# A change to a kernel

A Trainium2 kernel in raw Bass. Each change is traced through the code before it is run; then its result is given, and at the end why.

## The inputs

The reference program's inputs, by name, type and shape:

~~~text
x: float32 [4, 512, 512]
ctx_512: float32 [4, 512, 128]
L0_xattn_q_norm_w: float32 [512]
L0_xattn_k_norm_w: float32 [128]
L0_xattn_w_out: float32 [512, 512]
L0_ffn_W_router: float32 [512, 8]
L0_ffn_W_gate: float32 [512, 1376]
L0_ffn_W_up: float32 [512, 1376]
L0_ffn_W_down: float32 [1376, 512]
L0_ffn_sA_gate: float32 [512, 8]
L0_ffn_sB_gate: float32 [8, 1376]
L0_ffn_sA_up: float32 [512, 8]
L0_ffn_sB_up: float32 [8, 1376]
L0_ffn_sA_down: float32 [1376, 8]
L0_ffn_sB_down: float32 [8, 512]
L0_ffn_A_gate: float32 [8, 512, 8]
L0_ffn_B_gate: float32 [8, 8, 1376]
L0_ffn_A_up: float32 [8, 512, 8]
L0_ffn_B_up: float32 [8, 8, 1376]
L0_ffn_A_down: float32 [8, 1376, 8]
L0_ffn_B_down: float32 [8, 8, 512]
L0_ffn_expert_bias: float32 [8]
L1_xattn_W_k: float32 [128, 128]
L1_xattn_b_k: float32 [128]
L1_xattn_ln_gamma: float32 [512]
L1_xattn_ln_beta: float32 [512]
L1_ffn_router_w: float32 [64, 512]
L1_ffn_w_gate: float32 [64, 512, 192]
L1_ffn_w_up: float32 [64, 512, 192]
L1_ffn_w_down: float32 [64, 192, 512]
~~~

## The kernel

This version passes the check below. Parts that the changes do not touch are left out, as marked.

~~~python
import concourse.bass as bass
from concourse import mybir
F32 = mybir.dt.float32
F32R = mybir.dt.float32r
BF16 = mybir.dt.bfloat16
U32 = mybir.dt.uint32
U16 = mybir.dt.uint16
ALU = mybir.AluOpType
ACT = mybir.ActivationFunctionType
AX = mybir.AxisListType.X
P = 128
B, T, C = 4, 512, 512
NT = T // P
KC = C // P
H, G = 16, 4
HPG = H // G
HD = C // H
CKV = G * HD
# ... lines 19 to 35 left out
EDOWN, EREST = KC * 2 * F1, KC * 2 * F1 + C
ECOLS = EREST + CH
NTOK = B * T
SB, GE = 8, 8
SA = CAP // SB
# ... lines 41 to 46 stand in the diff
GATE_BANK, UP_BANK = {1: 4}, {1: 5}
ROWS = NTOK + P
HROW = C + E1
ABSENT = -3.0e38
EPS_LN, EPS_RMS, EPS_SIM = 1e-5, 1e-5, 1e-6
class Chain:
# ... lines 53 to 58 left out
    def post(self, instruction):
        self.n += 1
        instruction.then_inc(self.sem, 1)
        return self.n
    def need(self, n):
        self.engine.wait_ge(self.sem, self.base + n)
    def end(self):
        assert self.n == self.per, (self.sem, self.n, self.per)
def build(nc, x, ctx_in, w, out, hx, acc):
# ... lines 68 to 79 left out
    PS = nc.alloc_psum_tensor("PS", [P, 8 * 512], F32)
    def bank(i, a=0, b=512, parts=P):
        return PS[0:parts, i * 512 + a:i * 512 + b]
# ... lines 83 to 90 left out
    before = sb("before", [P, P], BF16)
# ... lines 92 to 102 left out
    wq_bc = sb("wq_bc", [P, C])
    wkn_bc = sb("wkn_bc", [P, CKV])
    cq = sb("cq", [P, NT, HD])
    sq = sb("sq", [P, NT, HD])
    ck = sb("ck", [P, NT, HD])
    sk = sb("sk", [P, NT, HD])
# ... lines 109 to 130 left out
    XIN = sb("XIN", [P, NT, C])
    CTX = sb("CTX", [P, NT, CKV])
# ... lines 133 to 141 left out
    XN = sb("XN", [P, NT, C])
# ... lines 143 to 145 left out
    FST6 = sb("FST6", [P, 2 * NT, 6])
    FMV = sb("FMV", [P, 2 * NT, 2])
    fvar, finv = sb("fvar", [P, 2 * NT]), sb("finv", [P, 2 * NT])
    fshift, fsquare = sb("fshift", [P, NT]), sb("fsquare", [P, NT])
    fscale = finv[:, NT:2 * NT]
# ... lines 151 to 225 left out
    assert place["at"] <= tables_base
    place["at"] = xtf_base
    wo_raw = sb("wo_raw", [P, KC, C])
    assert place["at"] <= attention_end
    place["at"] = tail_base + HROW * 4
    ac_raw = sb("ac_raw", [P, KC, PJ])
# ... lines 232 to 237 stand in the diff
        WE += [sb(f"WE{len(WE) + i}", [P, ECOLS]) for i in range(n)]
    xg_base = place["at"]
    XG = [sb(f"XG{s}", [P, HROW]) for s in range(NX)]
    HMT = [sb(f"HMT{s}", [P, 2, P]) for s in range(2)]
    assert place["at"] <= xtf_base
    place["at"] = xg_base
    HIGH4 = [sb(f"HIGH4_{t}", [P, E1 // GE, SA * GE], BF16) for t in range(NT)]
    LOW4 = [[sb(f"LOW4_{i}_{t}", [P, E1 // GE, SB * GE], BF16) for t in range(NT)] for i in range(3)]
# ... lines 246 to 258 left out
    def cols(g, width, at=0, n=None):
        n = width if n is None else n
        return slice(g * width + at, g * width + at + n) if isinstance(g, int) else bass.ds(g * width + at, n)
    def span(e, n):
        return slice(e * n, (e + 1) * n) if isinstance(e, int) else bass.ds(e * n, n)
    def row(g):
        return slice(g, g + 1) if isinstance(g, int) else bass.ds(g, 1)
    def rows(ap, n):
# ... lines 267 to 273 stand in the diff
             "xn_ready xT_ps xT_hi xT_lo pj_ps sig_ready lg_ready lx_ps lx_hi lx_lo wxT_ps wxT_sb "
             "wg_hi wg_lo wd_hi wd_lo gate_ps up_ps sil_ready hid_ready hh_ready hl_ready dn_ps ha_ps "
             "ld_ready ld_hi ld_lo ffn_ps x2_ready "
             "qv_ready xT3_ps xT3_sb o1_ps o1_sb sim_ps y_ready e_ready x3_step x3_ready "
             "xn4_ready xT4_ps xT4_sb lgt_ps lgt_max lgt_exp mk_ready pos_ps pos_taken high_ready low_ready tile_ps "
             "pair_out low_01 own_ready list_ps "
             "rw_sum shift_ready cov_ps cov_sb gam_ready gates_ready hx_stored out_stored dve_step  g_dve g_pool").split()
    S = {n: sem(n) for n in names}
    w_loaded = [sem("w_loaded0"), sem("w_loaded1")]
    M = {n: sem("m_" + n) for n in ("idx xgt_ps xgt_sb gu_ps sil wc hm_twice hm hmt_ps hmt_sb y_ps y_sb added".split())}
# ... lines 284 to 290 left out
    tables_loaded, setup_loaded, setup_dve, setup_act, pool_parts = (sem(n) for n in (
        "tables_loaded", "setup_loaded", "setup_dve", "setup_act", "pool_parts"))
    TURNING = [(ident, w["ident"]), (identb, w["identb"]), (mask_qk, w["mask_qk"])]
    TABLES_LOADED = 16 * (len(TURNING) + 6)
# ... lines 295 to 303 left out
    def alone(engine, name):
        engine.sem_inc(S["alone_" + name], 1)
# ... lines 306 to 354 left out
    class Ring:
# ... lines 356 to 359 left out
        def bank(self, *unit):
            return self.banks[self.at[unit] % len(self.banks)]
        def count(self, at, by):
            return sum(unit[-1] == by for unit in self.order[:at + 1])
        def turn(self, engine, *unit):
            engine.wait_ge(S["ring_ps"], 1 + self.base["ring_ps"] + self.at[unit] + 1)
# ... lines 366 to 396 left out
    with nc.Block() as block:
        @block.sync
        def _(sp):
            def load_batch(b):
# ... lines 401 to 412 stand in the diff
                sp.dma_start(dst[(slice(None),) * len(src.shape)], src).then_inc(setup_loaded, 16)
            sp.dma_start(bk_col[:, :], w["bk"].rearrange("(p a) -> p a", a=1)).then_inc(setup_loaded, 16)
            for dst, src, n in ((gam, w["gamma"], T), (bet, w["beta"], T), (ebias, w["ebias"], E0)):
                sp.dma_start(dst[:, :], bcast(src, n)).then_inc(setup_loaded, 16)
            sp.wait_ge(setup_dve, 1)
            sp.dma_start(hx[NTOK:ROWS, :], ZR[:, :]).then_inc(S["hx_stored"], 16)
            sp.dma_start(out[NTOK:ROWS, :], ZR[:, 0:C]).then_inc(S["out_stored"], 16)
            for t in range(ROWS // P):
                sp.dma_start(acc[t * P:(t + 1) * P, :], ZR[:, 0:C]).then_inc(acc_zeroed, 16)
            sp.wait_ge(acc_zeroed, 16 * (ROWS // P))
            alone(sp, "sp")
            for dst, src in LISTS:
                sp.dma_start(dst[(slice(None),) * len(src.shape)], src).then_inc(lists_loaded, 16)
            def load_expert(e, s):
                sp.dma_start(WE[s][:, :], w["we"][span(e, P), :]).then_inc(expert_loaded[s], 16)
            def feed(b):
                last = b == B - 1
                sp.wait_ge(S["pv_ps"], 1 + G * (b + 1))
# ... lines 431 to 433 left out
                if not last:
                    sp.wait_ge(S["x1_ready"], 1 + NT * (b + 1))
                    sp.wait_ge(S["ctxT_ps"], 1 + b + 1)
                    alone(sp, "sp")
                    load_batch(b + 1)
                def load_w(f, slot):
                    sp.wait_ge(S["wg_hi"], 1 + b * NF + f - 1)
                    sp.wait_ge(S["wg_lo"], 1 + b * NF + f - 1)
                    sp.wait_ge(S["wd_hi"], 1 + b * NF + f - 1)
# ... lines 443 to 445 left out
                for f in range(2, NF):
# ... lines 447 to 451 left out
                    if last and f == NF - 1:
                        sp.wait_ge(S["tile_ps"], 1 + NT * (B - 1))
                        sp.dma_start(SPREAD[:, :, :], w["spread"]).then_inc(spread_loaded, 16)
                if last:
                    sp.wait_ge(S["ffn_ps"], 1 + NT * B)
# ... lines 457 to 462 left out
                sp.dma_start(rows(out[span(b, T), :], NT), X[:, :, :]).then_inc(S["out_stored"], 16)
            def store_rows(b):
                sp.wait_ge(S["gates_ready"], 1 + b + 1)
                alone(sp, "sp")
                sp.dma_start(rows(hx[span(b, T), :], NT), HN[:, :, :]).then_inc(S["hx_stored"], 16)
# ... lines 468 to 471 left out
            sp.wait_ge(S["xn_ready"], 1 + NT * B + 2)
            alone(sp, "sp")
            sp.dma_start(rows(hidden_rows, NT)[:, 0:2, :], HN[:, 0:2, 0:C]).then_inc(S["hx_stored"], 16)
            sp.wait_ge(pool_parts, 3 + 2)
            alone(sp, "sp")
            sp.dma_start(rows(hidden_rows, NT)[:, 2:NT, :], HN[:, 2:NT, 0:C]).then_inc(S["hx_stored"], 16)
            sp.wait_ge(S["gates_ready"], 1 + B)
            alone(sp, "sp")
            sp.dma_start(rows(gate_cols, NT), HN[:, :, C:HROW]).then_inc(S["hx_stored"], 16)
            def reload(e, s, r):
                sp.wait_ge(M["y_ps"], 1 + e + 1 - NW)
                alone(sp, "sp")
                sp.wait_ge(expert_loaded[s], 16 * r)
                alone(sp, "sp")
                load_expert(e, s)
            experts(sp, reload, NW, E1)
# ... lines 488 to 500 stand in the diff
                pool.wait_ge(S["qab_ready"], 1 + NT * (fb - 1) + t + 1)
                if not isinstance(t, int):
                    alone(pool, "pool")
                pool.tensor_tensor(QR[:, row(t), :], qab[0].unsqueeze(1), qab[1].unsqueeze(1), ALU.add).then_inc(S["q_ready"], 1)
            gstep = Chain(pool, S["g_pool"], POOL_G)
            def stack_keys(gi, g):
# ... lines 507 to 509 left out
                alone(pool, "pool")
# ... lines 511 to 527 left out
            def first_group(fb):
                pool.wait_ge(S["q_ready"], 1 + NT * (fb + 1))
                pool.wait_ge(S["k_ready"], 1 + fb + 1)
# ... lines 531 to 533 left out
            def power(b, n, t0=0, t1=NT):
                pool.wait_ge(S["norm_in"], 1 + NORMS * b + n)
                dst = sm[5 if n == 3 else 1]
                pool.tensor_tensor(dst[:, t0:t1], sm[0][:, t0:t1], mhalf[:, t0:t1], ALU.pow).then_inc(S["norm_out"], 1)
# ... lines 538 to 541 left out
            def divide_y(b, t0, t1):
                pool.wait_ge(S["e_ready"], 1 + NT * b + t1)
                alone(pool, "pool")
                x3step(pool.tensor_tensor(sm[2][:, t0:t1], ssum[:, t0:t1], minus_one[:, t0:t1], ALU.pow))
            def x3(t):
                x3step(pool.tensor_scalar(Y[:, t, :], Y[:, t, :], sm[2][:, t:t + 1], None, ALU.mult))
                pool.tensor_tensor(X[:, t, :], Y[:, t, :], X[:, t, :], ALU.add).then_inc(S["x3_ready"], 1)
# ... lines 549 to 556 left out
            def ffn(b):
                last = b == B - 1
                def hidden(f, slot):
                    pool.wait_ge(S["hid_ready"], 1 + b * NF + f + 1)
                    pool.wait_ge(S["dn_ps"], 1 + b * NF + f - 1)
# ... lines 562 to 569 left out
                pool.wait_ge(S["dn_ps"], 1 + b * NF)
                hid_split(0)
                hidden_tail(0, 0)
                pool.wait_ge(S["kv_ps"], 1 + b + 1)
# ... lines 574 to 590 left out
            pool.wait_ge(S["stack_T"], 1 + 5)
# ... lines 592 to 605 left out
            for b in range(B - 1):
# ... lines 607 to 611 left out
                pool.wait_ge(S["stack_T"], 1 + 5 * (a + 1))
# ... lines 613 to 635 left out
            pool.wait_ge(S["hx_stored"], 16 * B)
            pool.wait_ge(S["shift_ready"], 1 + 2 * B + 2)
            for t in (2, 3):
                pool.tensor_scalar(HN[:, t, 0:C], X[:, t, :], sm[1][:, t:t + 1], sm[4][:, t:t + 1], ALU.mult,
                                   ALU.add).then_inc(pool_parts, 1)
# ... lines 641 to 648 left out
            def scatter(e, s, r):
# ... lines 650 to 652 left out
                pool.sem_inc(M["added"], 1)
# ... lines 654 to 663 left out
            pool.wait_ge(S["hx_stored"], 16 * (B + 3))
# ... lines 665 to 673 left out
            pool.wait_ge(S["out_stored"], 16 * (B + 1))
# ... lines 675 to 678 left out
            alone(pool, "pool")
# ... lines 680 to 683 left out
                pool.wait_ge(scattered[parity], 16 * (E1 // 2))
            pool.dma_start(out[0:NTOK, :].rearrange("(a f) c -> a (f c)", f=NT),
                           acc[0:NTOK, :].rearrange("(a f) c -> a (f c)", f=NT),
                           accum_op=ALU.add, max_dma_last_dim=8192).then_inc(combined, 16)
# ... lines 688 to 693 stand in the diff
            def first_stacks():
                act.wait_ge(S["f_dve"], FIRST["scaled"])
                for t in range(NT):
                    query_rows(t, 0, P)
                act.wait_ge(S["f_dve"], FIRST["keys"])
# ... lines 699 to 714 left out
            def first_group(fb):
                for item, bk in enumerate(FIRST_STACKS):
                    act.wait_ge(S["stack_T"], 1 + 5 * fb + item + 1)
                    act.activation(([KST] + QST)[item][:, :], bank(bk), ACT.Copy).then_inc(S["stack_sb_a"], 1)
            def exps(a, g, i):
# ... lines 720 to 722 left out
                for n in range(n0, n0 + nh):
                    c0, c = at + (n - n0) * width, t * HPG + n
                    act.activation(prob(t, n), PS[:, c0:c0 + (t + 1) * P], ACT.Exp, bias=NM[:, c:c + 1],
                                   accum_out=SSUM[:, c:c + 1]).then_inc(S["p_ready"], 1)
            def attention(a, turns, b):
                tail = b is not None
                def turned(g, t, n0, nh=1):
                    turns.turn(act, "P", g, t, n0, nh)
                    src = bank(turns.bank("P", g, t, n0, nh), 0, nh * (t + 1) * P)
                    src = src.rearrange("p (n j q) -> p n j q", n=nh, q=P) if t == 1 else src.rearrange(
                        "p (j q) -> p j q", q=P)
                    act.activation(prob_T(t, n0, nh), src, ACT.Copy).then_inc(S["ring_a"], 1)
                def stack(g, item, dst):
                    turns.turn(act, "stack", g, item)
                    act.activation(dst[:, :], bank(turns.bank("stack", g, item)), ACT.Copy).then_inc(S["ring_a"], 1)
                def normed_T(name, t):
                    turns.turn(act, name, t)
                    act.activation(XTF[:, :, t * P:(t + 1) * P], bank(turns.bank(name, t)).rearrange(
                        "p (k q) -> p k q", k=KC), ACT.Copy).then_inc(S["ring_a"], 1)
                def exp_y(t):
                    act.wait_ge(S["y_ready"], 1 + NT * b + t + 1)
                    act.activation(Y[:, t, :], Y[:, t, :], ACT.Exp, bias=nmx[:, t:t + 1],
                                   accum_out=ssum[:, t:t + 1]).then_inc(S["e_ready"], 1)
                def unload(g):
                    act.wait_ge(S["pv_ps"], 1 + a * G + g + 1)
                    act.wait_ge(S["o_ready"], 1 + a * G + g)
                    act.activation(UN[:, :], bank(6), ACT.Copy).then_inc(S["out_sb"], 1)
                def output_high():
                    act.wait_ge(S["o_ready"], 1 + G * (a + 1))
                    act.activation(OTH[:, G - 1, :], OT[:, (G - 1) % 2, :], ACT.Copy).then_inc(S["oT_last_hi"], 1)
# ... lines 753 to 827 left out
            def ffn(b):
                N0, N1 = NF // 2 + 1, NF // 2
                def wg_hi(f, slot, loads):
# ... lines 831 to 834 left out
                def wd_hi(slot):
# ... lines 836 to 864 left out
                def chunk(f, slot, next_loads):
# ... lines 866 to 871 left out
                    if f > 1:
                        act.wait_ge(S["dn_ps"], 1 + b * NF + f - 1)
# ... lines 874 to 876 left out
                for h in range(2):
                    act.wait_ge(S["lx_ps"], 1 + 2 * b + h + 1)
                    act.activation(LX1[0:RE, h, :], bank(6 + h, parts=RE), ACT.Copy).then_inc(S["lx_hi"], 1)
                    act.activation(LX2[:, h, :], bank(6 + h, parts=LRS), ACT.Copy).then_inc(S["lx_hi"], 1)
                act.wait_ge(S["wxT_ps"], 1 + b + 1)
                act.activation(WXT[:, :], bank(3, parts=LR), ACT.Copy).then_inc(S["wxT_sb"], 1)
# ... lines 883 to 889 left out
                act.activation(LDH[:, :], LD[:, :], ACT.Copy).then_inc(S["ld_hi"], 1)
            def last_tail(b):
                for t in range(NT):
                    act.wait_ge(S["xT3_ps"], 1 + t + 1)
                    act.activation(XTF[:, :, t * P:(t + 1) * P], bank(t).rearrange("p (k q) -> p k q", k=KC),
                                   ACT.Copy).then_inc(S["xT3_sb"], 1)
                for half in range(2):
                    act.wait_ge(S["o1_ps"], 1 + half + 1)
                    act.activation(OT1[:, half * 2 * P:(half + 1) * 2 * P], bank(4 + half, 0, 2 * P), ACT.Copy,
                                   scale=float(C) ** -0.5).then_inc(S["o1_sb"], 1)
                def exp_y(t):
                    act.wait_ge(S["y_ready"], 1 + NT * b + t + 1)
                    act.activation(Y[:, t, :], Y[:, t, :], ACT.Exp, bias=nmx[:, t:t + 1],
                                   accum_out=ssum[:, t:t + 1]).then_inc(S["e_ready"], 1)
                def turned(t):
                    act.wait_ge(S["xT4_ps"], 1 + NT * b + t + 1)
                    act.activation(XTF[:, :, t * P:(t + 1) * P], bank(t).rearrange("p (k q) -> p k q", k=KC),
                                   ACT.Copy).then_inc(S["xT4_sb"], 1)
# ... lines 908 to 915 left out
            def last_rows(b):
# ... lines 917 to 922 left out
                act.wait_ge(S["hx_stored"], 16 * (b + 1))
                act.wait_ge(S["shift_ready"], 1 + 2 * B + 2)
                for t in range(2):
                    act.activation(HN[:, t, 0:C], X[:, t, :], ACT.Identity, bias=sm[4][:, t:t + 1],
                                   scale=sm[1][:, t:t + 1]).then_inc(S["xn_ready"], 1)
                low_tile(0)
                for t in range(NT):
                    act.activation(UR[:, t, :], bank(4 + t, 0, E1), ACT.Exp, bias=nmx[:, t:t + 1],
                                   scale=sm[1][:, t:t + 1], accum_out=ssum[:, t:t + 1]).then_inc(S["lgt_exp"], 1)
# ... lines 932 to 973 left out
        def _(dve):
            step = Chain(dve, S["dve_step"], None)
            gstep = Chain(dve, S["g_dve"], DVE_G)
            fstep = Chain(dve, S["f_dve"], KSTEPS["f_dve"])
            def sig(instruction, name, value):
                instruction.then_inc(S[name], 1)
# ... lines 980 to 1011 stand in the diff
                return ap.rearrange("p (h d) -> p h d", d=HD)[:, :, a:z]
            def front_q(fb, t, qab=(QA, QB)):
                sc, mn = fscale[:, t:t + 1], FMV[:, NT + t, 0:1]
                def turned(dst, a0, a1, table, b0, b1):
                    return dve.scalar_tensor_tensor(out=heads(dst, b0, b1), in0=heads(XW, a0, a1), scalar=sc,
                                                    in1=table[:, t, b0:b1].unsqueeze(1).broadcast_to([P, H, b1 - b0]),
                                                    op0=ALU.mult, op1=ALU.mult)
                fstep(dve.scalar_tensor_tensor(out=XW, in0=XIN[:, t, :], scalar=mn, in1=wq_bc[:, :], op0=ALU.subtract,
                                               op1=ALU.mult))
                fstep(turned(qab[0], 0, HD, cq, 0, HD))
                fstep(turned(qab[1], ROT, HD, sq, 0, ROT))
                sig(turned(qab[1], 0, ROT, sq, ROT, HD), "qab_ready", NT * (fb - 1) + t + 1)
            def front_k(fb):
# ... lines 1025 to 1031 left out
                fstep(dve.tensor_tensor(per_row, per_row, wkn_bc[:, :].unsqueeze(1).broadcast_to([P, NT, CKV]), ALU.mult))
                fstep(turned(QA, 0, HD, ck, 0, HD))
                fstep(turned(QB, ROT, HD, sk, 0, ROT))
                fstep(turned(QB, 0, ROT, sk, ROT, HD))
                sig(dve.tensor_tensor(KR[:, :, :].rearrange("p t c -> p (t c)"), QA, QB, ALU.add), "k_ready", fb + 1)
            setup = Chain(dve, setup_dve, None)
            setup(dve.memset(ZR[:, :], 0.0))
            setup(dve.memset(zrow[:, :], 0.0))
            setup(dve.memset(mhalf[:, :], -0.5))
            setup(dve.memset(one[:, :], 1.0))
# ... lines 1042 to 1048 stand in the diff
                    return ap.rearrange("p t (g d) -> p t g d", d=HD)[:, :, :, a:z]
                def turned(dst, a0, a1, table, b0, b1):
                    return dve.tensor_tensor(parts(dst, b0, b1), parts(raw, a0, a1), per_tile(table, b0, b1, n), ALU.mult)
                fstep(dve.tensor_tensor(raw, CTX[:, :, c0:c1], finv[:, 0:NT].unsqueeze(2).broadcast_to([P, NT, c1 - c0]),
# ... lines 1053 to 1058 stand in the diff
            first = [sp.rearrange("p (t c) -> p t c", t=NT) for sp in (XW, QA, QB)]
            def first_turned(dst, a0, a1, table, b0, b1):
                def parts(ap, a, z):
                    return ap.rearrange("p t (h d) -> p t h d", d=HD)[:, :, :, a:z]
                return dve.tensor_tensor(parts(dst, b0, b1), parts(first[0], a0, a1), per_tile(table, b0, b1, HPG),
                                         ALU.mult)
            def first_query(g, part):
                sl = first_columns(g)
                if part == 0:
                    fstep(dve.tensor_tensor(first[0], X[:, :, sl], wq_bc[:, sl].unsqueeze(1).broadcast_to([P, NT, P]),
                                            ALU.mult))
                    fstep.post(first_turned(first[1], 0, HD, cq, 0, HD))
                else:
                    fstep.post(first_turned(first[2], ROT, HD, sq, 0, ROT))
                    fstep(first_turned(first[2], 0, ROT, sq, ROT, HD))
                    sig(dve.tensor_tensor(QR[:, :, sl], first[1], first[2], ALU.add), "q_ready", g + 1)
# ... lines 1075 to 1078 left out
                                  ks[:, :, :, 0, :], ALU.subtract).then_inc(S["stack_ready"], 1)
            def low_query(n):
                dve.wait_ge(setup_act, KEYS_HIGH + NT + n + 1)
                qs = QS[n][:, :, :].rearrange("p t (s r d) -> p t s r d", r=2, s=2)
                dve.tensor_tensor(qs[:, :, 1, :, :], QR[:, :, cols(0, P, n * HD, HD)].unsqueeze(2).broadcast_to(
# ... lines 1084 to 1096 stand in the diff
            low_keys()
            first_query(0, 1)
            for n in range(HPG):
                low_query(n)
            sig(first_keys(HD, CKV, (XW, QA, QB)), "k_ready", 1)
# ... lines 1102 to 1104 left out
            def variances(b, n, eps, t0=0, t1=NT):
                sig(dve.tensor_scalar(sm[0][:, t0:t1], MV[:, t0:t1, 1], eps, None, ALU.add), "norm_in", NORMS * b + n)
# ... lines 1107 to 1116 left out
            def x2(b, t):
                n = ranks_order(b).index(t) + 1
                dve.wait_ge(S["ffn_ps"], 1 + NT * b + n)
                dve.tensor_tensor(X[:, t, :], bank(4 + t), X[:, t, :], ALU.add).then_inc(S["x2_ready"], 1)
# ... lines 1121 to 1138 left out
            def divide_y(b, t0, t1):
                dve.wait_ge(S["e_ready"], 1 + NT * b + t1)
                step(dve.reciprocal(sm[2][:, t0:t1], ssum[:, t0:t1]))
            def x3(t):
                dve.scalar_tensor_tensor(out=X[:, t, :], in0=Y[:, t, :], scalar=sm[2][:, t:t + 1],
                                         in1=X[:, t, :], op0=ALU.mult, op1=ALU.add).then_inc(S["x3_ready"], 1)
# ... lines 1145 to 1147 left out
            def attention(a, turns, b):
# ... lines 1149 to 1154 left out
                def maximum(g, i):
                    gi = a * G + g
                    t, n0, nh, at, width = MAX_UNITS[i]
                    dve.wait_ge(S["s_ps"], 1 + MU * gi + i + 1)
                    src = PS[:, at:at + nh * width].rearrange("p (n k) -> p n k", n=nh)[:, :, 0:(t + 1) * P]
                    dve.tensor_reduce(NM[:, t * HPG + n0:t * HPG + n0 + nh], src, AX, ALU.max,
                                      negate=True).then_inc(S["s_max"], 1)
                def turned(g, t, n0, nh=1):
                    turns.turn(dve, "P", g, t, n0, nh)
                    src = bank(turns.bank("P", g, t, n0, nh), 0, nh * (t + 1) * P)
                    src = src.rearrange("p (n j q) -> p n j q", n=nh, q=P) if t == 1 else src.rearrange(
                        "p (j q) -> p j q", q=P)
                    dve.tensor_copy(prob_T(t, n0, nh), src).then_inc(S["ring_d"], 1)
                def stack(g, item, dst):
                    turns.turn(dve, "stack", g, item)
                    dve.tensor_copy(dst[:, :], bank(turns.bank("stack", g, item))).then_inc(S["ring_d"], 1)
                def divisors(g):
                    dve.wait_ge(S["p_ready"], 1 + GP * (a * G + g + 1))
# ... lines 1173 to 1177 left out
                def normalise(g):
# ... lines 1179 to 1183 left out
                    dve.wait_ge(S["out_sb"], 1 + a * G + g + 1)
# ... lines 1185 to 1353 left out
                dve.wait_ge(S["tile_ps"], 1 + NT * b + 2 * q + 2)
# ... lines 1355 to 1374 left out
                dve.wait_ge(S["tile_ps"], 1 + NT * B)
# ... lines 1376 to 1533 left out
            def last_tail(b):
# ... lines 1535 to 1547 left out
                dve.wait_ge(S["sim_ps"], 1 + 3)
                similarity_variances(b, bank(5, 0, NT), step)
                similarity_scales(b)
                def y(t):
                    dve.wait_ge(S["sim_ps"], 1 + 4 + t)
# ... lines 1553 to 1558 left out
                def top(t):
                    dve.wait_ge(S["lgt_ps"], 1 + b + t + 1)
# ... lines 1561 to 1609 left out
                dve.wait_ge(S["lgt_exp"], 1 + b + NT)
# ... lines 1611 to 1615 left out
                dve.wait_ge(S["hx_stored"], 16 * (b + 1))
# ... lines 1617 to 1647 left out
            def expert(e, s, r):
                expert_T(e - 1, (s - 1) % 2)
                dve.wait_ge(gathered[s], 16 * (r + 1))
                gated(e, s, r)
            experts(dve, expert, 1, E1)
# ... lines 1653 to 1658 stand in the diff
                return pe.matmul(dst, a[1], b_[0], start=False, stop=last, **kw)
            def masks(at, nh, width, c):
                per = min(nh, 512 // width)
                for n in range(0, nh, per):
# ... lines 1663 to 1666 left out
            def scores(gi, i):
# ... lines 1668 to 1673 left out
                masks(at, nh, width, t * P).then_inc(S["s_ps"], 1)
            def ranks_out(b, t):
                sl = slice(t * P, (t + 1) * P)
                three(bank(4 + t), (LDH[:, sl], LDL[:, sl]), (bdH[:, :], bdL[:, :]), False, True,
                      skip_group_check=True).then_inc(S["ffn_ps"], 1)
            def keep_clock(bk, n):
                for _ in range(n):
                    pe.matmul(bank(bk).rearrange("p (r k) -> p r k", k=P), identb[:, :],
                              mask_qk[:, :].unsqueeze(1).broadcast_to([P, NT, P]), start=True, stop=True)
            def first_group(fb):
                b = fb - 1
                def stack(item):
                    pe.wait_ge(S["stack_ready"], 1 + 5 * G * fb + item + 1)
                    for t in range(NT):
                        mm = pe.transpose(bank(FIRST_STACKS[item], t * P, (t + 1) * P), ([KS] + QS)[item][:, t, :],
# ... lines 1689 to 1694 stand in the diff
                stack(2)
                if fb > 0:
                    pe.wait_ge(S["ld_ready"], 1 + b + 1)
                stack(3)
                if fb > 0:
                    pe.wait_ge(S["ld_lo"], 1 + b + 1)
                    ranks_out(b, RANKS[0])
                pe.wait_ge(S["stack_sb_a"], 1 + 5 * fb + 3)
# ... lines 1703 to 1706 left out
                pe.wait_ge(S["stack_sb_a"], 1 + 5 * fb + 5)
# ... lines 1708 to 1711 left out
            def attention(a, turns, b):
                tail = b is not None
                def scores_next(g, i):
                    before = (g, i - 2) if i >= 2 else (g - 1, i + 4)
                    pe.wait_ge(S["p_ready"], 1 + GP * (a * G + before[0]) + UNIT_PROBS[before[1]])
# ... lines 1717 to 1719 left out
                def turn(g, t, n0, nh=1):
                    first = {3: 0, 2: 4, 1: 8, 0: 12}[t]
                    pe.wait_ge(S["p_ready"], 1 + GP * (a * G + g) + first + n0 + nh)
                    turns.free(pe, "P", g, t, n0, nh)
                    bk = turns.bank("P", g, t, n0, nh)
# ... lines 1725 to 1728 left out
                    mm.then_inc(S["ring_ps"], 1)
                def stack(g, item):
                    pe.wait_ge(S["stack_ready"], 1 + 5 * (a * G + g) + item + 1)
                    turns.free(pe, "stack", g, item)
                    bk = turns.bank("stack", g, item)
                    for t in range(NT):
                        mm = pe.transpose(bank(bk, t * P, (t + 1) * P), ([KS] + QS)[item][:, t, :], ident[:, :])
                    mm.then_inc(S["ring_ps"], 1)
                def times_v(g):
                    turns.all_out(pe, [unit[:-1] for unit in turns.order if unit[0:2] == ("P", g)])
                    pe.wait_ge(S["out_sb"], 1 + a * G + g)
# ... lines 1740 to 1745 left out
                    mm.then_inc(S["pv_ps"], 1)
                def inverse(g):
                    pe.wait_ge(S["sums_inv"], 1 + a * G + g + 1)
                    turns.free(pe, "inverse", g)
                    bk = turns.bank("inverse", g)
# ... lines 1751 to 1753 left out
                    mm.then_inc(S["ring_ps"], 1)
                def normed_T(t):
                    pe.wait_ge(S["xn4_ready"], 1 + NT * b + t + 1)
                    if t == 0:
                        pe.wait_ge(S["out_sb"], 1 + (a + 1) * G)
                    if t == 3:
                        pe.wait_ge(S["xT4_sb"], 1 + NT * b + 1)
# ... lines 1761 to 1763 left out
                    mm.then_inc(S["xT4_ps"], 1)
                def keys_out():
# ... lines 1766 to 1770 left out
                    mm.then_inc(S["ring_ps"], 1)
                def similarity(t):
                    pe.wait_ge(S["gam_ready"], 1 + b + 1)
                    turns.free(pe, "sim", t)
                    pe.matmul(bank(turns.bank("sim", t)), OT1[:, t * P:(t + 1) * P], KVT[:, :], start=True,
                              stop=True).then_inc(S["ring_ps"], 1)
                def spread():
                    turns.out(pe, "o1")
                    pe.wait_ge(S["cov_sb"], 1 + b + 1)
                    turns.free(pe, "var")
                    pe.matmul(bank(turns.bank("var")), COV[:, :], OT1[:, :], start=True,
                              stop=True).then_inc(S["ring_ps"], 1)
                def spread_rows():
                    turns.out(pe, "var")
                    turns.free(pe, "vrow")
                    bk = turns.bank("vrow")
# ... lines 1787 to 1789 left out
                    mm.then_inc(S["ring_ps"], 1)
                def row_T(t):
                    pe.wait_ge(S["x2_ready"], 1 + NT * b + RANKS.index(t) + 1)
                    turns.free(pe, "xT3", t)
                    bk = turns.bank("xT3", t)
                    for k in range(KC):
                        mm = pe.transpose(bank(bk, k * P, (k + 1) * P), X[:, t, k * P:(k + 1) * P], ident[:, :])
                    mm.then_inc(S["ring_ps"], 1)
                def logits():
                    pe.wait_ge(S["xT4_sb"], 1 + NT * (b + 1))
# ... lines 1800 to 1940 left out
                        one_hots(3, HIGH[t % 2], LOW[t % 2], t % 2 == 0, t % 2 == 1).then_inc(S["tile_ps"], 1)
# ... lines 1942 to 1952 left out
                    one_hots(0, HIGH4[t], LOW4[2][t], False, t == NT - 1).then_inc(S["tile_ps"], 1)
# ... lines 1954 to 1960 left out
            def ffn(b):
# ... lines 1962 to 1989 left out
                def weights(f, slot, h, k0=0, k1=KC):
                    hi, lo = WHI[slot], WLO[slot]
                    for k in range(k0, k1):
                        c0 = k * 2 * P + h * P
                        three(half_bank(f, h), (hi[:, c0:c0 + P], lo[:, c0:c0 + P]), (XTH[:, k, :], XTL[:, k, :]),
                              k == 0, False)
                def lora(f, slot, h):
                    c0 = WB1 + h * P
# ... lines 1998 to 2008 left out
                def down_first():
# ... lines 2010 to 2031 left out
                    mm.then_inc(S["dn_ps"], 1)
                def down(f, slot):
# ... lines 2034 to 2042 left out
                    mm.then_inc(S["dn_ps"], 1)
                pe.wait_ge(S["cov_sb"], 1 + b + 1)
# ... lines 2045 to 2050 left out
                for h in range(2):
                    for t in range(NT):
                        mm = pe.transpose(bank(6 + h, t * P, (t + 1) * P, parts=LRS), LG[:, t, h, :], ident[:, :])
                    mm.then_inc(S["lx_ps"], 1)
                for t in range(NT):
                    mm = pe.transpose(bank(3, t * P, (t + 1) * P, parts=LR), WX[:, t, 0:LR], ident[:, :])
                mm.then_inc(S["wxT_ps"], 1)
# ... lines 2058 to 2078 left out
                three(bank(2, parts=LR), (hi[:, WAD:WAD + LR], lo[:, WAD:WAD + LR]), (HH[slot][:, :], HL[slot][:, :]),
                      False, True, skip_group_check=True).then_inc(S["ha_ps"], 1)
# ... lines 2081 to 2084 left out
                mm.then_inc(S["dn_ps"], 1)
            def last_tail(b):
# ... lines 2087 to 2097 left out
                for half in range(2):
                    pe.wait_ge(S["xT3_sb"], 1 + 2 * half + 2)
# ... lines 2100 to 2102 left out
                    mm.then_inc(S["o1_ps"], 1)
                for half in range(2):
                    pe.wait_ge(S["o1_sb"], 1 + half + 1)
                    pe.matmul(bank(6 + half, 0, 2 * P), COV[:, :], OT1[:, half * 2 * P:(half + 1) * 2 * P], start=True,
                              stop=True).then_inc(S["sim_ps"], 1)
                def similarity(t):
                    pe.matmul(bank(t), OT1[:, t * P:(t + 1) * P], KVT[:, :], start=True,
                              stop=True).then_inc(S["sim_ps"], 1)
                def logits(t):
                    pe.wait_ge(S["xT4_sb"], 1 + NT * b + t + 1)
# ... lines 2113 to 2115 left out
                    mm.then_inc(S["lgt_ps"], 1)
# ... lines 2117 to 2120 left out
                mm.then_inc(S["sim_ps"], 1)
# ... lines 2122 to 2124 left out
                keep_clock(6, 10)
                row_T(0, "x3_ready", "xT4_ps")
                keep_clock(6, 2)
                logits(0)
                row_T(1, "x3_ready", "xT4_ps")
                keep_clock(6, 1)
                row_T(2, "x3_ready", "xT4_ps")
                logits(1)
                row_T(3, "x3_ready", "xT4_ps")
# ... lines 2134 to 2141 stand in the diff
                ffn(b)
                first_group(b + 1)
                attention(b + 1, ring(b + 1), b)
            ffn(B - 1)
            last_tail(B - 1)
# ... lines 2147 to 2185 left out
                expert_in(e, s, r, lambda: expert_T(e - 1, (s - 1) % NW))
                if not last:
                    gathered_T(e + 1, (s + 1) % NW, r + (s + 1) // NW)
                expert_out(e - 1, (s - 1) % NW, r if s else r - 1)
# ... lines 2190 to 2198 stand in the diff
    c = {}
    c["ident"] = np.eye(P, dtype=np.float32)
    bf = mybir.dt.np(BF16)
    c["identb"] = np.eye(P).astype(bf)
# ... lines 2203 to 2220 left out
    c["cos_q"], c["sin_q"], c["cos_k"], c["sin_k"] = tiled(cos * scale), tiled(sin * scale), tiled(cos), tiled(sin)
# ... lines 2222 to 2279 left out
~~~

## The check

Each version is built for the chip and then run in the instruction-level simulator with its race detector on. The run must end, and the outputs must be finite and agree with the reference within bounds. A version can fail by a data race, a semaphore race, a deadlock, NaN or inf, wrong values, a read of memory that it has not written, or a refusal by the build. The simulator fills memory that was never written with NaN and refuses most reads of bytes that still belong to an earlier tile.

## Change 1, to the kernel above

~~~diff
--- before.py
+++ after.py
@@ -41,6 +41,11 @@
 NW = NX = 12
 NY = 6
 AHEAD = 8
+FILL = (38, 6)
+BY_ACT = set("stack_sb_a p_ready ring_a e_ready out_sb oT_last_hi xT4_sb lgt_exp ctxT_sb kv_act kv_row wg_hi wd_hi xn_ready "
+             "xT_hi cov_sb sig_ready sil_ready lx_hi wxT_sb ld_hi xT3_sb o1_sb".split())
+BY_PE = set("s_ps ffn_ps stack_T ring_ps pv_ps xT3_ps xT4_ps lgt_ps rw_sum ctxT_ps kvT_ps op_ps kv_ps pos_ps tile_ps list_ps "
+            "xT_ps pj_ps cov_ps gate_ps up_ps dn_ps lx_ps wxT_ps ha_ps o1_ps sim_ps".split())
 FAR = 1024.0
 NORMS = 5
 TURNED_BANK = (6, 7, 4, 5)
@@ -232,6 +237,7 @@
     bd_raw = sb("bd_raw", [LR, C])
     assert place["at"] <= tail_base + NT * HROW * 4
     ZR = HN[:, 0, :]
+    ZB = ZR.bitcast(BF16)
     WE = []
     for base, n in ((tables_base, 4), (xin_base, 1), (qr_base, 1), (region, NW - 6)):
         place["at"] = base
@@ -267,7 +273,7 @@
         return ap.rearrange("(t p) c -> p t c", p=P)
     def bcast(ap, n):
         return ap.rearrange("(a n) -> a n", a=1).broadcast_to([P, n])
-    names = ("x_loaded ctx_loaded f_in f_out f_dve alone_dve alone_pool alone_sp "
+    names = ("x_loaded x_first ctx_loaded f_in f_out f_dve alone_dve alone_pool alone_sp "
              "qab_ready q_ready k_ready norm_in norm_out ctxT_ps ctxT_sb kvT_ps kv_ps kv_act kv_row "
              "stack_ready stack_T stack_sb_a s_ps s_max p_ready ring_ps ring_a ring_d pv_ps out_sb sums_inv o_ready "
              "oT_hi oT_lo oT_last_hi oT_last_lo op_ps x1_ready "
@@ -401,12 +407,16 @@
                 ctx_rows, x_rows = ((ap[b * T:(b + 1) * T, :] if isinstance(b, int) else ap[bass.ds(b * T, T), :])
                                     for ap in (ctx_in, x))
                 sp.dma_start(CTX[:, :, :], rows(ctx_rows, NT)).then_inc(S["ctx_loaded"], 16)
-                sp.dma_start(XIN[:, :, :], rows(x_rows, NT)).then_inc(S["x_loaded"], 16)
+                if b == 0:
+                    sp.dma_start(XIN[:, 0:2, :], rows(x_rows, NT)[:, 0:2, :]).then_inc(S["x_first"], 16)
+                    sp.dma_start(XIN[:, 2:NT, :], rows(x_rows, NT)[:, 2:NT, :]).then_inc(S["x_loaded"], 16)
+                else:
+                    sp.dma_start(XIN[:, :, :], rows(x_rows, NT)).then_inc(S["x_loaded"], 16)
             load_batch(0)
-            for dst, src in ((cq, w["cos_q"]), (sq, w["sin_q"]), (ck, w["cos_k"]), (sk, w["sin_k"])):
+            sp.dma_start(wkn_bc[:, :], bcast(w["wkn"], CKV)).then_inc(tables_loaded, 16)
+            for dst, src in ((ck, w["cos_k"]), (sk, w["sin_k"]), (cq, w["cos_q"]), (sq, w["sin_q"])):
                 sp.dma_start(dst[:, :, :], src).then_inc(tables_loaded, 16)
-            for dst, src, n in ((wq_bc, w["wq"], C), (wkn_bc, w["wkn"], CKV)):
-                sp.dma_start(dst[:, :], bcast(src, n)).then_inc(tables_loaded, 16)
+            sp.dma_start(wq_bc[:, :], bcast(w["wq"], C)).then_inc(tables_loaded, 16)
             for dst, src in TURNING:
                 sp.dma_start(dst[:, :], src).then_inc(tables_loaded, 16)
             for dst, src in CONSTANTS:
@@ -488,13 +498,13 @@
         @block.gpsimd
         def _(pool):
             for name in S:
-                if name not in BY_DMA:
+                if name not in BY_DMA | BY_ACT | BY_PE:
                     pool.sem_inc(S[name], 1)
             for name in M:
                 pool.sem_inc(M[name], 1)
             def front_power(fb, n):
                 pool.wait_ge(S["f_in"], 1 + 2 * fb + n)
-                part = slice(NT, 2 * NT) if n == 1 else slice(0, NT)
+                part = slice(0, NT) if n == 1 else slice(NT, 2 * NT)
                 ins = pool.tensor_tensor(finv[:, part], fvar[:, part], mhalf[:, part], ALU.pow)
                 ins.then_inc(S["f_out"], 1)
             def front_q(fb, t, qab=(QA, QB)):
@@ -688,6 +698,8 @@
             pool.wait_ge(combined, 16)
         @block.scalar
         def _(act):
+            for name in sorted(BY_ACT):
+                act.sem_inc(S[name], 1)
             def query_rows(t, c0, c1):
                 act.activation(X[:, t, c0:c1], XIN[:, t, c0:c1], ACT.Identity, bias=fshift[:, t:t + 1],
                                scale=fscale[:, t:t + 1]).then_inc(setup_act, 1)
@@ -980,32 +992,29 @@
                 dve.wait_ge(S[name], 1 + value)
             def front_norms(fb):
                 fstep.base, fstep.n = front_base(fb) if fb else 0, 0
+                def statistics(i0, i1):
+                    alone(dve, "dve")
+                    for i in range(i0, i1):
+                        n = fstep.post(dve.bn_stats(FST6[:, i, :], CTX[:, i, :] if i < NT else XIN[:, i - NT, :]))
+                    return n
+                def aggregates(i0, n):
+                    fstep.need(n)
+                    alone(dve, "dve")
+                    for i in range(i0, i0 + NT):
+                        n = fstep.post(dve.bn_aggr(FMV[:, i, :], FST6[:, i, :]))
+                    fstep.need(n)
                 dve.wait_ge(S["ctx_loaded"], 16 * (fb + 1))
-                alone(dve, "dve")
-                for i in range(2 * NT):
-                    if i == NT:
-                        dve.wait_ge(S["x_loaded"], 16 * (fb + 1))
-                        alone(dve, "dve")
-                    ins = dve.bn_stats(FST6[:, i, :], CTX[:, i, :] if i < NT else XIN[:, i - NT, :])
-                    if i < 2 * NT - 1:
-                        ins.then_inc(S["f_dve"], 1)
-                        fstep.n += 1
-                    else:
-                        fstep(ins)
-                for i in (*range(NT, 2 * NT), *range(NT)):
-                    alone(dve, "dve")
-                    ins = dve.bn_aggr(FMV[:, i, :], FST6[:, i, :])
-                    if i % NT < NT - 1:
-                        ins.then_inc(S["f_dve"], 1)
-                        fstep.n += 1
-                        continue
-                    fstep(ins)
-                    if i >= NT:
-                        sig(dve.tensor_scalar(fvar[:, NT:2 * NT], FMV[:, NT:2 * NT, 1], 1.0 + EPS_RMS, EPS_LN * EPS_RMS,
-                                              ALU.mult, ALU.add), "f_in", 2 * fb + 1)
+                aggregates(0, statistics(0, NT))
                 fstep(dve.tensor_tensor(fsquare[:, :], FMV[:, 0:NT, 0], FMV[:, 0:NT, 0], ALU.mult))
                 fstep(dve.tensor_tensor(fsquare[:, :], fsquare[:, :], FMV[:, 0:NT, 1], ALU.add))
-                sig(dve.tensor_scalar(fvar[:, 0:NT], fsquare[:, :], EPS_RMS, None, ALU.add), "f_in", 2 * fb + 2)
+                sig(dve.tensor_scalar(fvar[:, 0:NT], fsquare[:, :], EPS_RMS, None, ALU.add), "f_in", 2 * fb + 1)
+                if fb == 0:
+                    dve.wait_ge(S["x_first"], 16)
+                    statistics(NT, NT + 2)
+                dve.wait_ge(S["x_loaded"], 16 * (fb + 1))
+                aggregates(NT, statistics(NT + 2 if fb == 0 else NT, 2 * NT))
+                sig(dve.tensor_scalar(fvar[:, NT:2 * NT], FMV[:, NT:2 * NT, 1], 1.0 + EPS_RMS, EPS_LN * EPS_RMS,
+                                      ALU.mult, ALU.add), "f_in", 2 * fb + 2)
             def front_scales(fb):
                 dve.wait_ge(S["f_out"], 1 + 2 * fb + 2)
             def heads(ap, a, z):
@@ -1042,7 +1051,7 @@
             setup(dve.memset(minus_one[:, :], -1.0))
             def per_tile(table, b0, b1, n):
                 return table[:, :, b0:b1].unsqueeze(2).broadcast_to([P, NT, n, b1 - b0])
-            def first_keys(c0, c1, spare):
+            def first_keys(c0, c1, spare, between=lambda: None):
                 n, width = (c1 - c0) // HD, NT * (c1 - c0)
                 raw, ka, kb = (sp[:, 0:width].rearrange("p (t c) -> p t c", t=NT) for sp in spare)
                 def parts(ap, a, z):
@@ -1053,6 +1062,7 @@
                                         ALU.mult))
                 fstep(dve.tensor_tensor(raw, raw, wkn_bc[:, c0:c1].unsqueeze(1).broadcast_to([P, NT, c1 - c0]), ALU.mult))
                 fstep.post(turned(ka, 0, HD, ck, 0, HD))
+                between()
                 fstep.post(turned(kb, ROT, HD, sk, 0, ROT))
                 fstep(turned(kb, 0, ROT, sk, ROT, HD))
                 return dve.tensor_tensor(KR[:, :, c0:c1], ka, kb, ALU.add)
@@ -1084,13 +1094,14 @@
                     [P, NT, 2, HD]), qs[:, :, 0, :, :], ALU.subtract).then_inc(S["stack_ready"], 1)
             front_norms(0)
             setup.need(setup.n)
+            def row_shifts():
+                front_scales(0)
+                fstep(dve.scalar_tensor_tensor(out=fshift[:, :], in0=FMV[:, NT:2 * NT, 0], scalar=-1.0, in1=fscale,
+                                               op0=ALU.mult, op1=ALU.mult))
+                assert fstep.n == FIRST["scaled"], fstep.n
+            dve.wait_ge(tables_loaded, TABLES_LOADED)
             dve.wait_ge(S["f_out"], 1 + 1)
-            fstep(dve.scalar_tensor_tensor(out=fshift[:, :], in0=FMV[:, NT:2 * NT, 0], scalar=-1.0, in1=fscale,
-                                           op0=ALU.mult, op1=ALU.mult))
-            assert fstep.n == FIRST["scaled"], fstep.n
-            dve.wait_ge(tables_loaded, TABLES_LOADED)
-            front_scales(0)
-            fstep(first_keys(0, HD, [XN[:, 3, i * P:(i + 1) * P] for i in range(3)]))
+            fstep(first_keys(0, HD, [XN[:, 3, i * P:(i + 1) * P] for i in range(3)], row_shifts))
             assert fstep.n == FIRST["keys"], fstep.n
             dve.wait_ge(setup_act, QUERY_ROWS)
             first_query(0, 0)
@@ -1653,6 +1664,8 @@
             expert_T(E1 - 1, 1)
         @block.tensor
         def _(pe):
+            for name in sorted(BY_PE):
+                pe.sem_inc(S[name], 1)
             def three(dst, a, b_, first, last, **kw):
                 pe.matmul(dst, a[0], b_[0], start=first, stop=False, **kw)
                 pe.matmul(dst, a[0], b_[1], start=False, stop=False, **kw)
@@ -1689,6 +1702,8 @@
                                           ident[:, :])
                     mm.then_inc(S["stack_T"], 1)
                 stack(0)
+                if fb == 0:
+                    keep_clock(7, FILL[1])
                 stack(1)
                 if b > 0:
                     pe.wait_ge(S["pair_out"], 1 + 2 * b)
@@ -2134,8 +2149,12 @@
                 logits(2)
                 logits(3)
                 last_list()
+            def unread(bk, n):
+                for _ in range(n):
+                    pe.matmul(bank(bk), ZB[:, 0:P], ZB[:, P:P + 512], start=True, stop=True)
+            pe.wait_ge(setup_dve, 1)
+            unread(7, FILL[0])
             pe.wait_ge(tables_loaded, TABLES_LOADED)
-            keep_clock(7, 10)
             first_group(0)
             attention(0, ring(0), None)
             for b in range(B - 1):
@@ -2190,9 +2209,9 @@
             experts(pe, expert, 1, E1)
             expert_T(E1 - 1, (E1 - 1) % NW)
             expert_out(E1 - 1, (E1 - 1) % NW, (E1 - 1) // NW)
-BY_DMA = {"x_loaded", "ctx_loaded", "hx_stored", "out_stored", "dve_step", "g_dve", "g_pool", "f_dve"}
+BY_DMA = {"x_loaded", "x_first", "ctx_loaded", "hx_stored", "out_stored", "dve_step", "g_dve", "g_pool", "f_dve"}
 KSTEPS = {"f_dve": 35, "f_more": 11, "g_dve": 1, "g_pool": 5}
-FIRST = {"scaled": 19, "keys": 25}
+FIRST = {"scaled": 22, "keys": 25}
 def shape_constants():
     import numpy as np
     p = np.arange(P)
~~~

### Trace

1. Hunks in order.
   - Constants: `FILL`, `BY_ACT`, `BY_PE`.
   - `ZB` is a bf16 view of `ZR = HN[:, 0, :]`.
   - New semaphore `x_first`. Batch 0's `XIN` load is split into tiles 0:2 (`x_first`) and 2:4 (`x_loaded`).
   - Table loads are reordered.
   - The starting +1 on many semaphores moves from Pool to ACT and PE.
   - `front_power` swaps its two halves of `finv`.
   - `front_norms` treats CTX before XIN. `f_in` 1 and 2 swap meaning.
   - `first_keys` gains `between`, and the `fshift` step moves inside it.
   - PE: 38 zero matmuls on bank 7 after `setup_dve` replace `keep_clock(7, 10)`. Six `keep_clock(7, ..)` follow `stack(0)` at fb 0.
   - `BY_DMA` gains `x_first`; `FIRST["scaled"]` becomes 22.

2. Starting increments. Does each name still get exactly one? Pool skips `BY_DMA | BY_ACT | BY_PE`, and ACT and PE loop over their own sets. Every word of both strings occurs in `names`, so no lookup fails, and the two sets share no word. Neither contains a `BY_DMA` name. Each semaphore therefore keeps its offset of 1, and `x_first` has none, matching `wait_ge(S["x_first"], 16)`.

3. Is each moved name produced by its new starter? Printed ACT producers cover `stack_sb_a`, `p_ready`, `ring_a`, `e_ready`, `out_sb`, `oT_last_hi`, `xT4_sb`, `lgt_exp`, `xn_ready`, `lx_hi`, `wxT_sb`, `ld_hi`, `xT3_sb` and `o1_sb`. Printed PE producers cover `s_ps`, `ffn_ps`, `stack_T`, `ring_ps`, `pv_ps`, `xT4_ps`, `dn_ps`, `lx_ps`, `wxT_ps`, `ha_ps`, `o1_ps`, `sim_ps`, `lgt_ps` and `tile_ps`. For these, the starting +1 and later +1s come from one engine, so a wait at 1 + k has fewer possible makers than before. The producers of `kv_act`, `kv_row`, `cov_sb`, `sig_ready` and `rw_sum` are left out. The values still add up for them: a wait at 1 + k needs the start and k products.

4. Load split. DVE waits `x_first` 16, takes statistics of `XIN[:, 0]` and `XIN[:, 1]`, then waits `x_loaded` 16 and takes tiles 2 and 3. The Trainium skill's DMA page says only the full 16 of a transfer's semaphore means its data landed, and that DMAs in flight should not share one. Here each half has its own. For batch 1, `x_loaded` reaches 32 and the wait is 16 * 2 = 32. ACT's `query_rows` reads all four tiles behind `f_dve` >= 22, which follows both DVE waits. Could `b` be a runtime value, making `b == 0` meaningless? `feed` already uses `last = b == B - 1` as a Python condition, and `load_batch(0)` passes an int.

5. Tables. The new order is `wkn`, `ck`, `sk`, `cq`, `sq`, `wq`: six, plus `TURNING`. This equals `16 * (len(TURNING) + 6)`. The printed waits ask for the full total, so order within it does not matter.

6. `front_norms(0)` by count. `statistics(0, 4)` gives 4 and `need(4)` precedes the aggregates, giving 8 with `need(8)`. The two `fsquare` steps give 10. The third writes `fvar[:, 0:4]` and signals `f_in` = 2. Then 2 statistics (12), 2 more (14), `need(14)`, 4 aggregates (18), `need(18)`, then `fvar[:, 4:8]` and `f_in` = 3. The ignored return value 12 is harmless: 14 covers it. For fb > 0 the sum is 4 + 4 + 2 + 4 + 4 = 18, the same as the old 8 + 8 + 2, so `KSTEPS["f_dve"]` still holds. Fewer `alone` calls remain, yet each group of `bn_stats` or `bn_aggr` still has one after its wait.

7. Pool side. n = 1 waits `f_in` >= 2 and raises `fvar[:, 0:4]`; n = 2 waits 3 and takes 4:8. Both match the order DVE now writes. At fb > 0 does Pool overwrite a half of `finv` in use? The visible readers, the key and query products, are earlier DVE work or batch 0's ACT rows, which DVE collected with its waits on `setup_act`. `front_scales` waits for both halves. Nothing in `front_norms` waits on `f_out`, so no cycle forms.

8. First keys. DVE waits tables, then `f_out` >= 2, which is now the context half, exactly what `first_keys` multiplies by (`finv[:, 0:NT]`). Counts: raw 19, raw times `wkn` 20, `ka` 21, then `between()`: wait `f_out` 3, `fshift` 22, assertion holds. `kb` is 23, its second part 24, the outer `fstep` 25, which meets `FIRST["keys"]`. The step at 22 waits for itself, so `ka` is also done. `fshift` reads `FMV` 4:8 (ready since 18) and `fscale` (ready at `f_out` 3). The second call of `first_keys` uses the empty default.

9. ACT behind 22. Value 22 needs all 22 increments, `fshift` included, so bias and scale are both written. Pool's write of `fscale` reaches ACT through DVE's wait on `f_out`. That chain holds.

10. `unread(7, 38)`. `setup_dve` >= 1 is met by the first setup instruction, `memset(ZR)`. Only DVE increments it. `ZB` has 2 * `HROW` bf16 columns, more than 1024, and columns 0:640 are used: zeros, written. Both operands are bf16 in SBUF and the output is 512 fp32, one bank, with `start=True`. These are legal and finite.

11. Who overwrites `ZR` while PE reads it? `ac_raw` starts at `tail_base + HROW * 4`, so that raw load skips the first row. The `LISTS` loads run after `acc_zeroed` and nothing orders them with PE. Do they land on `ZR`? Their addresses are left out. The stores `hx[NTOK:ROWS]` and `out[NTOK:ROWS]` also read `ZR`, and no printed wait for their semaphores precedes `LISTS`. The skill's DMA page does not order DMAs of one queue. `XN[:, 3]`, written early by DVE, is unordered with those stores, so an overlap there would already have been a race in the passing version, and the two should be apart. Later `HN` writers use results of PE work issued after the fillers, and matmuls complete in program order.

12. Bank 7. The fillers precede every group on PE. Does `keep_clock(7, 6)` destroy `stack(0)`? `FIRST_STACKS` is left out. At fb > 0 the same function issues `ranks_out` onto `bank(4 + t)` with `start` False, which needs banks 4 to 7 to hold partial sums while the stacks are written. That points to stacks outside 4 to 7. `identb` and `mask_qk` are covered by PE's `TABLES_LOADED` wait. Bank 7 has no reader before later PE work starts it anew.

13. Weighing. Counts, halves and table totals close exactly. The riskiest new access is PE's read of `ZR` without a completion signal, closed at its start by `pe.wait_ge(setup_dve, 1)` and at its end by in-order PE completion ahead of the `HN` writers. Remaining doubts are the hidden `LISTS` addresses and `FIRST_STACKS`. The forecast is that the version passes.

Verdict before the run: it passes the check (chance of passing: 79 in 100).

### Result

The version passed the check. It also gave the right result on a Trainium2 chip.

## Why change 1 passed

A near version failed with a semaphore race:

~~~text
SemaphoreRace: DVE (I-4000) waits for semaphore $104 f_out >= 2, which can be met by Activation (I-2261) (incremented it to 1), Pool (I-853) (incremented it to 2) and also by Pool (I-853) (incremented it to 2), Pool (I-855) (incremented it to 3): on hardware the wait may pass after either.
~~~

From that version to this one:

~~~diff
--- before.py
+++ after.py
@@ -43,5 +43,8 @@
 AHEAD = 8
 FILL = (38, 6)
-SET_BY_ACT = 64
+BY_ACT = set("stack_sb_a p_ready ring_a e_ready out_sb oT_last_hi xT4_sb lgt_exp ctxT_sb kv_act kv_row wg_hi wd_hi xn_ready "
+             "xT_hi cov_sb sig_ready sil_ready lx_hi wxT_sb ld_hi xT3_sb o1_sb".split())
+BY_PE = set("s_ps ffn_ps stack_T ring_ps pv_ps xT3_ps xT4_ps lgt_ps rw_sum ctxT_ps kvT_ps op_ps kv_ps pos_ps tile_ps list_ps "
+            "xT_ps pj_ps cov_ps gate_ps up_ps dn_ps lx_ps wxT_ps ha_ps o1_ps sim_ps".split())
 FAR = 1024.0
 NORMS = 5
@@ -495,6 +498,6 @@
         @block.gpsimd
         def _(pool):
-            for name in names[SET_BY_ACT:]:
-                if name not in BY_DMA:
+            for name in S:
+                if name not in BY_DMA | BY_ACT | BY_PE:
                     pool.sem_inc(S[name], 1)
             for name in M:
@@ -696,7 +699,6 @@
         @block.scalar
         def _(act):
-            for name in names[:SET_BY_ACT]:
-                if name not in BY_DMA:
-                    act.sem_inc(S[name], 1)
+            for name in sorted(BY_ACT):
+                act.sem_inc(S[name], 1)
             def query_rows(t, c0, c1):
                 act.activation(X[:, t, c0:c1], XIN[:, t, c0:c1], ACT.Identity, bias=fshift[:, t:t + 1],
@@ -1663,4 +1665,6 @@
         @block.tensor
         def _(pe):
+            for name in sorted(BY_PE):
+                pe.sem_inc(S[name], 1)
             def three(dst, a, b_, first, last, **kw):
                 pe.matmul(dst, a[0], b_[0], start=first, stop=False, **kw)
~~~

The fragile place is the starting +1 that every wait written as 1 + k assumes. DVE waits `dve.wait_ge(S["f_out"], 1 + 1)` before it reads the context half of `finv`. Pool makes both products in `front_power`, through `ins.then_inc(S["f_out"], 1)`.

In the near version `names[:SET_BY_ACT]` gave the start of `f_out` to ACT. The message states the rule: value 2 can come from ACT (I-2261) plus Pool (I-853), or from Pool (I-853) plus Pool (I-855). Nothing orders ACT's start with Pool's products, so the wait does not show which product met it.

Here Pool starts every name outside `BY_DMA | BY_ACT | BY_PE`. `f_out` is in none of them, so `pool.sem_inc(S[name], 1)` and both products stand in Pool's one stream: value 2 is the start plus the first product. `BY_ACT` and `BY_PE` likewise give a start to the engine that makes the products, wherever the producers are printed.

`f_in` has two incrementing engines: Pool starts it and DVE signals it. Its printed waiters are Pool, whose own start precedes `pool.wait_ge(S["f_in"], 1 + 2 * fb + n)`, and DVE, which in `sig` waits after each of its increments before it makes the next.

The trace in hindsight. The forecast was right, but the deciding risk was only half closed. Step 3 has the useful test, that start and products come from one engine, for names given to ACT and PE. It never applies it to `f_out`, which stays with Pool.

Step 3 is false where it says "a wait at 1 + k needs the start and k products". A sum does not name its makers: k + 1 products can also reach 1 + k, as the message shows with two Pool increments reaching 2.

Steps 3, 7, 11 and 12 leaned on left-out lines; step 11 also on the passing version having been clean, step 12 on an inference about `FIRST_STACKS`. The pass shows no reported conflict in the `ZR` reads or bank 7 fillers, but does not reveal those addresses or banks.

To carry over. When a semaphore's starting increment moves to another engine, check for each name that every wait on it can be met by only one set of increments, for instance because this engine also makes the later increments, or because its start is ordered before those later increments or before every wait on the name, or because each increment a wait is not meant to count is ordered after that wait; a correct total is not enough.
